# A change to a kernel

A Trainium2 kernel in raw Bass. Each change is traced through the code before it is run; then its result is given, and at the end why.

## The inputs

From the reference program:

~~~python
kernel_name = 'mk_pixart_seq_d1_seqx_r2_338e10'
~~~

The reference program's inputs, by name, type and shape:

~~~text
x: float32 [1, 4096, 512]
ctx_1024: float32 [1, 3202, 512]
cond_1024: float32 [1, 512]
L0_xcond_Wq: float32 [512, 512]
L0_xcond_bq: float32 [512]
L0_xcond_Wkv: float32 [512, 1024]
L0_xcond_bkv: float32 [1024]
L0_xcond_Wp: float32 [512, 512]
L0_xcond_bp: float32 [512]
L0_xcond_Wss_q: float32 [512, 1024]
L0_xcond_bss_q: float32 [1024]
L0_xcond_Wss_kv: float32 [512, 1024]
L0_xcond_bss_kv: float32 [1024]
~~~

## The kernel

This version passes the check below. Parts that the changes do not touch are left out, as marked.

~~~python
from contextlib import ExitStack
import concourse.bass as bass
from concourse import mybir
P = 128
F32 = mybir.dt.float32
I32 = mybir.dt.int32
ALU = mybir.AluOpType
ACT = mybir.ActivationFunctionType
AX_X = mybir.AxisListType.X
RMAX = bass.bass_isa.ReduceOp.max
ds = bass.ds
EPS = 1e-5
NH = 16
SHIFT_OK_SUM = 1e25
SHIFT_OK_RECIP = 1e20
def cross_attention(nc, x, ctx, cond, Wq, bq, Wkv, bkv, Wp, bp, Wss_q, bss_q, Wss_kv, bss_kv, out):
    _, LQ, H = x.shape
    LKV = ctx.shape[1]
    DH = H // NH
    FT = H // P
    HG = P // DH
    NG = NH // HG
    QB = 512
    NB = LQ // QB
    TPB = QB // P
    NT = LKV // P
    TAIL = LKV - NT * P
    CT = 5
    NC = NT // CT
    KB = -(-LKV // QB)
    KP = KB * QB
    RING = 3
    PR = 5
    ADDS = NT - 1
    LAST = NG - 1
    ITEMS = 2 * NT + 1
    UNITS = NG * NB
    SCALE = float(DH) ** -0.5
    assert DH == 32 and HG == 4 and TAIL * HG <= 32 and ITEMS % RING == 0 and NT % PR == 0 and NT % CT == 0
    assert LKV - (KB - 1) * QB == P + TAIL and NB % 2 == 0 and KB == NB - 1
    x2, ctx2, out2 = x[0], ctx[0], out[0]
    q_dram = nc.dram_tensor("q_full", [H, LQ], F32).ap()
    k_dram = nc.dram_tensor("k_full", [H, KP], F32).ap()
    v_dram = nc.dram_tensor("v_full", [KP, H], F32).ap()
    xt_dram = nc.dram_tensor("ctx_t", [H, KP], F32).ap()
    xb_dram = nc.dram_tensor("x_bias", [LQ, H], F32).ap()
    o_dram = nc.dram_tensor("o_sums", [H, LQ], F32).ap()
    l_dram = nc.dram_tensor("l_sums", [NH, LQ], F32).ap()
    r_dram = nc.dram_tensor("l_recip", [NH, LQ], F32).ap()
    START = 64
    def raise_to_start(eng, sems):
        for s in sems:
            eng.sem_inc(s, START)
    outer = ExitStack()
    flag = outer.enter_context(nc.sbuf_tensor("flag", [1, 1], I32))
    flag_ready = outer.enter_context(nc.semaphore("flag_ready"))
    def again(eng):
        eng.wait_ge(flag_ready, 1)
        return eng.If(eng.value_load(flag[0:1, 0:1], min_val=0, max_val=1))
    def prologue():
        with ExitStack() as st:
            def sb(name, shape, dt=F32):
                return st.enter_context(nc.sbuf_tensor(name, shape, dt))
            def sem(name):
                return st.enter_context(nc.semaphore(name))
            ident = sb("ident", [P, P])
            one1 = sb("one1", [1, 1])
            cond_c = sb("cond_c", [P, FT])
            silu_e = sb("silu_e", [P, FT])
            silu_d = sb("silu_d", [P, FT])
            silu_r = sb("silu_r", [P, FT])
            silu_c = sb("silu_c", [P, FT])
            wss = [sb(f"wss{i}", [P, FT, 2 * H]) for i in range(2)]
            bss = sb("bss", [1, 2, 2 * H])
            ss_row = sb("ss_row", [1, 2, 2 * H])
            mod = sb("mod", [P, 2, 2 * FT])
            wq = sb("wq", [P, FT, H])
            wk0 = sb("wk0", [P, FT, P])
            wv0 = sb("wv0", [P, FT, P])
            bq_c = sb("bq_c", [P, FT])
            bk_c = sb("bk_c", [P, FT])
            bv0_b = sb("bv0_b", [P, TPB, P])
            bp_b = sb("bp_b", [P, H])
            xin = [sb(f"xin{i}", [P, TPB, H]) for i in range(2)]
            hn = [sb(f"hn{i}", [P, TPB, H]) for i in range(2)]
            xt = [sb(f"xt{i}", [P, FT, QB]) for i in range(2)]
            qk = [sb(f"qk{i}", [P, FT, QB]) for i in range(2)]
            vs = sb("vs", [P, TPB, P])
            xb = sb("xb", [P, TPB, H])
            stats = sb("stats", [P, TPB, 6])
            aggr = sb("aggr", [P, TPB, 2])
            var_eps = sb("var_eps", [P, TPB])
            minus_half = sb("minus_half", [P, TPB])
            rstd = sb("rstd", [P, TPB])
            bank = st.enter_context(nc.psum_tensor("bank", [P, 8, 512], F32))
            consts = sem("consts")
            cond_in = sem("cond_in")
            wss_part_in = [[sem(f"wss_in{w}{half}") for half in range(2)] for w in range(2)]
            bss_in = sem("bss_in")
            bp_in = sem("bp_in")
            weights_in = sem("weights_in")
            silu_step = sem("silu_step")
            ss_done = sem("ss_done")
            ss_rows = sem("ss_rows")
            ss_cols = sem("ss_cols")
            mod_ready = sem("mod_ready")
            first_in = [sem(f"first_in{i}") for i in range(2)]
            x_in = [sem(f"x_in{i}") for i in range(2)]
            rstd_ready = sem("rstd_ready")
            xb_ready = sem("xb_ready")
            wait_carrier = sem("wait_carrier")
            sp_carrier = sem("sp_carrier_p")
            stat_step = sem("stat_step")
            h_ready = sem("h_ready")
            t_ready = sem("t_ready")
            xt_ready = sem("xt_ready")
            proj_done = sem("proj_done")
            qk_ready = sem("qk_ready")
            v_ready = sem("v_ready")
            xb_out = sem("xb_out")
            xt_out = [sem(f"xt_out{i}") for i in range(2)]
            qk_out = [sem(f"qk_out{i}") for i in range(2)]
            v_out = sem("v_out")
            from_start = [stat_step, h_ready, t_ready, xt_ready, proj_done, qk_ready, v_ready, v_out, xb_out]
            from_start += qk_out + xt_out
            class Blk:
                def __init__(self, half, off, kv, last=False):
                    self.half, self.off, self.kv, self.last = half, off, kv, last
                    self.n = 2 * half + off
                    self.par = off % 2
                    self.use = half + off // 2
                    self.stored = NB * FT + (self.n - NB) if kv else self.n * FT
                    self.results = NB * FT + 2 * (self.n - NB) if kv else self.n * FT
                    self.m_tiles = 1 if kv else FT
                def token0(self):
                    return (self.n - NB) * QB if self.kv else self.n * QB
            N_ALL = NB + KB
            def ahead(b, d):
                if isinstance(b.half, int):
                    n = b.n + d
                    return Blk(n // 2, n % 2, n >= NB, n == N_ALL - 1) if n < N_ALL else None
                return Blk(b.half, b.off + d, b.kv)
            def blocks(eng):
                with eng.Fori(0, NB // 2 - 1) as i:
                    yield Blk(i, 0, False)
                    yield Blk(i, 1, False)
                yield Blk(NB // 2 - 1, 0, False)
                yield Blk(NB // 2 - 1, 1, False)
                with eng.Fori(NB // 2, (N_ALL - 3) // 2) as i:
                    yield Blk(i, 0, True)
                    yield Blk(i, 1, True)
                for n in range(N_ALL - 3, N_ALL):
                    yield Blk(n // 2, n % 2, True, n == N_ALL - 1)
            with nc.Block() as block:
                @block.sync
                def _(sp):
                    def first_load(b):
                        sp.dma_start(xin[b][:, :, :], x2[b * QB:(b + 1) * QB, :].rearrange("(j p) f -> p j f", p=P)
                                     ).then_inc(first_in[b], 16)
                    sp.dma_start(cond_c[:, :], cond[0].rearrange("(t p) -> p t", p=P),
                                 allow_slow_non_contiguous=True).then_inc(cond_in, 16)
                    for w, bias in enumerate((bss_q, bss_kv)):
                        sp.dma_start(bss[:, w, :], bias.rearrange("(a n) -> a n", a=1)).then_inc(bss_in, 16)
                    for w, weight in enumerate((Wss_q, Wss_kv)):
                        for k in range(0, FT, 2):
                            rows = weight[k * P:(k + 2) * P, :].rearrange("(t p) n -> p t n", p=P)
                            sp.dma_start(wss[w][:, k:k + 2, :], rows).then_inc(wss_part_in[w][k // 2], 16)
                        if w == 0:
                            sp.dma_start(bp_b[:, :], bp.rearrange("(a n) -> a n", a=1)
                                         .broadcast_to([P, H])).then_inc(bp_in, 16)
                        first_load(w)
                    for b in blocks(sp):
                        cols = ds(b.token0(), QB)
                        if b.kv:
                            sp.wait_ge(xt_ready, START + FT * (b.n + 1))
                            sp.dma_start(xt_dram[:, cols].rearrange("(t p) q -> p t q", p=P),
                                         xt[b.par][:, :, :]).then_inc(xt_out[b.par], 16)
                        dst = (k_dram if b.kv else q_dram)[0:b.m_tiles * P, :]
                        sp.wait_ge(qk_ready, START + b.stored + b.m_tiles)
                        sp.sem_inc(sp_carrier, 1)
                        sp.dma_start(dst[:, cols].rearrange("(t p) q -> p t q", p=P),
                                     qk[b.par][:, 0:b.m_tiles, :]).then_inc(qk_out[b.par], 16)
                        if b.kv:
                            sp.wait_ge(v_ready, START + b.n - NB + 1)
                            sp.dma_start(v_dram[cols, 0:P].rearrange("(j p) f -> p j f", p=P),
                                         vs[:, :, :]).then_inc(v_out, 16)
                    for par in range(2):
                        sp.wait_ge(qk_out[par], START + 16 * ((N_ALL + 1 - par) // 2))
                        sp.wait_ge(xt_out[par], START + 16 * ((KB + 1 - par) // 2))
                    sp.wait_ge(v_out, START + 16 * KB)
                    sp.wait_ge(xb_out, START + 16 * NB)
                @block.gpsimd
                def _(pool):
                    raise_to_start(pool, from_start)
                    nc.gpsimd.memset(ident[:, :], 0.0).then_inc(consts, 1)
                    nc.gpsimd.memset(one1[:, :], 1.0).then_inc(consts, 1)
                    nc.gpsimd.memset(minus_half[:, :], -0.5).then_inc(consts, 1)
                    pool.wait_ge(consts, 3)
                    nc.gpsimd.affine_select(out=ident[:, :], in_=ident[:, :], compare_op=ALU.not_equal, fill=1.0,
                                            base=0, pattern=[[-1, P]], channel_multiplier=1).then_inc(consts, 1)
                    def inverse_deviation(b):
                        pool.wait_ge(stat_step, START + 3 * (b.n + 1))
                        nc.gpsimd.tensor_tensor(rstd[:, :], var_eps[:, :], minus_half[:, :],
                                                ALU.pow).then_inc(rstd_ready, 1)
                    def load(b):
                        pool.wait_ge(h_ready, START + b.n - 1)
                        src = ctx2 if b.kv else x2
                        full = 1 if b.last else TPB
                        pool.dma_start(xin[b.par][:, 0:full, :],
                                     src[ds(b.token0(), P * full), :].rearrange("(j p) f -> p j f", p=P)
                                     ).then_inc(x_in[b.par], 16)
                        if b.last:
                            pool.dma_start(xin[b.par][0:TAIL, full, :], ctx2[NT * P:LKV, :]).then_inc(x_in[b.par], 16)
                    inverse_deviation(Blk(0, 0, False))
                    for first, end, kv in ((1, NB // 2, False), (NB // 2, N_ALL // 2, True)):
                        with pool.Fori(first, end) as half:
                            load(Blk(half, 0, kv))
                            inverse_deviation(Blk(half - 1, 1, kv))
# ... lines 219 to 243 left out
                    def transposes(b):
                        pe.wait_ge(h_ready, START + b.n + 1)
                        for f in range(FT):
                            pe.wait_ge(xt_ready, START + FT * (b.n - 1) + f + 1)
                            for j in range(TPB):
                                mm = nc.tensor.transpose(bank[:, f, j * P:(j + 1) * P],
                                                         hn[b.par][:, j, f * P:(f + 1) * P], ident[:, :])
                            mm.then_inc(t_ready, 1)
# ... lines 252 to 293 left out
                    def modulate(b):
                        first_kv = isinstance(b.n, int) and b.n == NB
                        act.wait_ge(proj_done, START + b.results - (2 if b.kv and not first_kv else FT))
                        if b.kv:
                            act.wait_ge(xt_out[b.par], START + 16 * (b.use - NB // 2))
                        w = 1 if b.kv else 0
                        for f in range(FT):
                            act.wait_ge(t_ready, START + FT * b.n + f + 1)
                            nc.scalar.activation(xt[b.par][:, f, :], bank[:, f, :], ACT.Identity,
                                                 scale=mod[:, w, f:f + 1],
                                                 bias=mod[:, w, FT + f:FT + f + 1]).then_inc(xt_ready, 1)
                    def store_residual(b):
                        act.wait_ge(xb_ready, b.n + 1)
                        act.dma_start(xb_dram[ds(b.token0(), QB), :].rearrange("(j p) f -> p j f", p=P),
                                     xb[:, :, :]).then_inc(xb_out, 16)
# ... lines 309 to 341 left out
                    def scale(b):
                        if not b.kv:
                            dve.wait_ge(xb_out, START + 16 * b.n)
                            for j in tiles:
                                i = nc.vector.tensor_tensor(xb[:, j, :], xin[b.par][:, j, :], bp_b[:, :], ALU.add)
                            i.then_inc(xb_ready, 1)
                        dve.wait_ge(t_ready, START + FT * (b.n - 1))
                        dve.wait_ge(rstd_ready, b.n + 1)
                        for j in tiles:
                            i = nc.vector.tensor_scalar(hn[b.par][:, j, :], xin[b.par][:, j, :], aggr[:, j, 0:1],
                                                        rstd[:, j:j + 1], ALU.subtract, ALU.mult)
                        i.then_inc(h_ready, 1)
                    def normalise(b):
                        statistics(b)
                        scale(b)
# ... lines 357 to 388 left out
    def attention_and_check():
        with ExitStack() as st:
            def sb(name, shape, dt=F32):
                return st.enter_context(nc.sbuf_tensor(name, shape, dt))
            def sem(name):
                return st.enter_context(nc.semaphore(name))
# ... lines 395 to 424 left out
            def quarter(i):
                return work[:, i * W5:(i + 1) * W5].rearrange("p (g q) -> p g q", g=NG)
# ... lines 427 to 435 left out
            ring = st.enter_context(nc.psum_tensor("ring", [P, 2 * RING, 512], F32))
            o_ps = st.enter_context(nc.psum_tensor("o_ps", [P, 512], F32))
            l_ps = st.enter_context(nc.psum_tensor("l_ps", [P, 512], F32))
            consts = sem("consts_a")
            fills = sem("fills")
            exact_consts = sem("exact_consts")
            k_in = [sem(f"k_in{c}") for c in range(NC)]
            tail_in = sem("tail_in")
# ... lines 444 to 491 left out
            AT_L = 4
            AT_K = 7
            V_STEPS = (18, 18, 18, 19, 19, 19, 20, 20, 21, 21, 22, 22, 23, 23, 24, 24)
            AT_Y = (0, 9, 14, 19)
            AT_SAMPLE = 18
            class Unit:
                def __init__(self, G, half, par):
                    self.G, self.par = G, par
                    self.b = 2 * half + par
                    self.u = G * NB + self.b
                    self.use = G * (NB // 2) + half
                    self.starts_group = isinstance(half, int) and half == 0 and par == 0
            def groups(eng):
                yield 0
                with eng.Fori(1, LAST) as g:
                    yield g
            def scores_done(U, n):
                return U.u * ITEMS + n + 1
            def add_of(t):
                return max(t - 1, 1) if t < 2 or t > 3 else 2
            def rows_of(h):
                return slice(h * DH, (h + 1) * DH)
            def load_q(sp, g, U):
                sp.wait_ge(o_ready, START + U.u - 1)
                sp.dma_start(qs[U.par][:, :], q_dram[ds(g * P, P), ds(U.b * QB, QB)]).then_inc(q_in[U.par], 16)
            def load_keys(sp, g, G, parts=range(NC)):
                for c in parts:
                    sp.wait_ge(pv_done, START + (G * NB - 1) * NT + CT * (c + 1))
                    keys = slice(c * CT * P, (c + 1) * CT * P)
                    sp.dma_start(ks[:, keys], k_dram[ds(g * P, P), keys]).then_inc(k_in[c], 16)
                    sp.dma_start(vg[:, c * CT:(c + 1) * CT, :],
                                 v_dram[keys, ds(g * P, P)].rearrange("(t p) n -> p t n", p=P)).then_inc(k_in[c], 16)
            def load_tail(sp, g, G):
                sp.wait_ge(o_ready, START + G * NB)
                for h in range(HG):
                    sp.dma_start(kt[rows_of(h), h * TAIL:(h + 1) * TAIL],
                                 k_dram[ds(g * P + h * DH, DH), NT * P:LKV]).then_inc(tail_in, 16)
                    sp.dma_start(vt[TAIL * h:TAIL * (h + 1), h * DH:(h + 1) * DH],
                                 v_dram[NT * P:LKV, ds(g * P + h * DH, DH)]).then_inc(tail_in, 16)
            def store_o(sp, g, U):
                sp.wait_ge(o_taken, START + U.u + 1)
                sp.dma_start(o_dram[ds(g * P, P), ds(U.b * QB, QB)], o_sb[:, :]).then_inc(o_out, 16)
            def store_l(sp, g, U):
                sp.wait_ge(l_taken, START + U.u + 1)
                sp.dma_start(l_dram[ds(g * HG, HG), ds(U.b * QB, QB)], l_sb[0:P:DH, :]).then_inc(l_out, 16)
            def load_task_weights(sp, g):
                sp.wait_ge(v_done, START + KB * g)
                for w, col in ((wk, 0), (wv, H)):
                    sp.dma_start(w, Wkv[:, ds((g + 1) * P + col, P)].rearrange("(t p) n -> p t n", p=P)
                                 ).then_inc(task_w_in, 16)
                sp.dma_start(bk_c, bkv[ds((g + 1) * P, P)].rearrange("(p a) -> p a", a=1)).then_inc(task_w_in, 16)
                for j in range(TPB):
                    sp.dma_start(bv_b[:, j, :], bkv[ds((g + 1) * P + H, P)].rearrange("(a n) -> a n", a=1)
                                 .broadcast_to([P, P])).then_inc(task_w_in, 16)
            TASK_W = 16 * (3 + TPB)
            class Task:
                def __init__(self, g, b):
                    self.g, self.b = g, b
                    self.t = g * KB + b
            def load_xt(sp, T):
                sp.wait_ge(kv_ready, START + 2 * T.t)
                sp.sem_inc(sp_carrier, 1)
                sp.dma_start(xt, xt_dram[:, ds(T.b * QB, QB)].rearrange("(t p) q -> p t q", p=P)).then_inc(xt_in, 16)
            def store_k(sp, T):
                cols = ds(T.b * QB, QB)
                rows = ds((T.g + 1) * P, P)
                sp.wait_ge(k_done, START + T.t + 1)
                sp.dma_start(k_dram[rows, cols], k_st).then_inc(k_out, 16)
            def store_v(sp, T):
                cols = ds(T.b * QB, QB)
                rows = ds((T.g + 1) * P, P)
                sp.wait_ge(v_done, START + T.t + 1)
                sp.dma_start(v_dram[cols, rows].rearrange("(j p) f -> p j f", p=P), v_st).then_inc(v_out, 16)
            def load_xy(sp, b, half):
                sp.wait_ge(y_out[half], START + 16 * b)
                sp.dma_start(xy[:, 2 * half:2 * half + 2, :],
                             xb_dram[ds(b * QB + 2 * half * P, 2 * P), :].rearrange("(j p) f -> p j f", p=P)
                             ).then_inc(xy_in[half], 16)
            def store_y(sp, b, half):
                sp.wait_ge(y_added, START + TPB * b + 2 * half + 2)
                sp.dma_start(out2[ds(b * QB + 2 * half * P, 2 * P), :].rearrange("(j p) f -> p j f", p=P),
                             xy[:, 2 * half:2 * half + 2, :]).then_inc(y_out[half], 16)
            def invert(sp, b, groups):
                cols, heads = ds(b * QB, QB), groups * HG
                rows = heads * P // NH
                sp.wait_ge(l_out, START + 16 * (LAST * NB + b + (1 if groups == NG else 0)))
                sp.dma_start(l_blk[0:rows, :], l_dram[0:heads, cols].rearrange("h (a q) -> h a q", a=P // NH)
                             ).then_inc(l_blk_in, 16)
                sp.wait_ge(r_blk_done, b + 1)
                sp.dma_start(r_dram[0:heads, cols].rearrange("h (a q) -> h a q", a=P // NH), r_blk[0:rows, :]
                             ).then_inc(r_blk_out, 16)
            def fetch(sp, b, groups):
                cols = ds(b * QB, QB)
                sp.wait_ge(o_out, START + 16 * (LAST * NB + b + (1 if groups == NG else 0)))
                sp.wait_ge(on_ready, START + b)
                sp.dma_start(o_in[:, 0:groups, :], o_dram[0:groups * P, cols].rearrange("(g p) q -> p g q", p=P)
                             ).then_inc(or_in, 16)
                sp.wait_ge(r_blk_out, 16 * (b + 1))
                for j in range(HG):
                    src = r_dram[0:groups * HG, cols].rearrange("(g j) q -> j g q", j=HG)[j:j + 1, :, :]
                    sp.dma_start(r_b[j * DH:(j + 1) * DH, 0:groups, :], src.broadcast_to([DH, groups, QB])
                                 ).then_inc(or_in, 16)
            def transfers(sp):
# ... lines 595 to 608 left out
                    def unit(U, prev, nxt):
                        load_q(sp, g, nxt)
                        load_xt(sp, Task(g, U.b))
                        store_o(sp, g, prev)
                        store_v(sp, Task(g, prev.b))
                        store_l(sp, g, prev)
                        store_k(sp, Task(g, U.b))
# ... lines 616 to 625 left out
                U = [Unit(LAST, b // 2, b % 2) for b in range(NB)]
# ... lines 627 to 664 left out
            def exact_transfers(sp):
                with sp.Fori(0, NG) as g:
                    G = g + NG
# ... lines 668 to 682 left out
            def load_sums(queue, runs):
                queue.wait_ge(l_out, START + 16 * runs * UNITS)
                queue.dma_start(l_all, l_dram.rearrange("h (a q) -> (h a) q", a=P // NH)).then_inc(l_in, 16)
            def store_reciprocals(sp):
                sp.wait_ge(r_ready, 2)
                sp.dma_start(r_dram.rearrange("h (a q) -> (h a) q", a=P // NH), r_all).then_inc(r_out, 16)
                sp.wait_ge(r_out, 16)
            def sample_maxima(pool):
                with pool.Fori(0, NG) as G:
                    pool.wait_ge(sample_max, G + 1)
                    pool.sem_inc(wait_carrier, 1)
                    nc.gpsimd.partition_all_reduce(g_max[:, :], s_max[:, :], P, RMAX).then_inc(group_max, 1)
            def pe_run(pe, exact):
# ... lines 696 to 717 left out
                def tail_scores(U):
                    bank = 2 * ((ITEMS - 1) % RING)
                    pe.wait_ge(e_done, U.u * ITEMS + ITEMS - RING)
                    if U.starts_group and not exact:
                        pe.wait_ge(tail_in, 128 * (U.G + 1))
                    mm = nc.tensor.matmul(ring[0:HG * TAIL, bank, :], kt[:, :], qs[U.par][:, :],
                                          start=True, stop=not exact)
                    if exact:
                        mm = nc.tensor.matmul(ring[0:HG * TAIL, bank, :], row_tail[:, :], m_row[:, :],
                                              start=False, stop=True)
                    mm.then_inc(s_ready, 1)
                def weigh(U, t):
                    pe.wait_ge(e_done, scores_done(U, 2 * t + 1))
                    if t == 0:
                        pe.wait_ge(o_taken, START + U.u)
                    for h in range(HG):
                        cols = slice(h * DH, (h + 1) * DH)
                        mm = nc.tensor.matmul(o_ps[cols, :], vg[:, t, cols], pt[t % PR][:, h, :],
                                              start=(t == 0), stop=False, skip_group_check=True)
                    mm.then_inc(pv_done, 1)
                def weigh_tail(U):
                    pe.wait_ge(e_done, scores_done(U, ITEMS - 1))
                    nc.tensor.matmul(o_ps[:, :], vt[:, :], pt_tail[U.par][:, :], start=False, stop=True,
                                     skip_group_check=True).then_inc(o_ready, 1)
                def denominators(U, steps=(0, 1)):
                    for step in steps:
                        if step == 0:
                            pe.wait_ge(l_taken, START + U.u)
                            pe.wait_ge(p_added, START + ADDS * (U.u + 1))
                            for h in range(HG):
                                nc.tensor.matmul(l_ps[h * DH:(h + 1) * DH, :], ones[:, :], acc[U.par][:, h, :],
                                                 start=True, stop=False, skip_group_check=True)
                        else:
                            nc.tensor.matmul(l_ps[:, :], ones_blk[:, :], pt_tail[U.par][:, :], start=False, stop=True,
                                             skip_group_check=True).then_inc(l_ready, 1)
                def unit(U, nxt, side):
                    for t in range(NT):
                        if t < NT - 1:
                            scores(U, t + 1)
                        else:
                            tail_scores(U)
                        weigh(U, t)
                        if t == NT - 1:
                            if nxt is not None:
                                scores(nxt, 0)
                            weigh_tail(U)
                        side(t)
                def first_sample():
                    pe.wait_ge(q_in[0], 16)
                    pe.wait_ge(k_in[0], 32)
                    for h in range(HG):
                        mm = nc.tensor.matmul(ring[:, h, 0:P], ks[rows_of(h), 0:P], qs[0][rows_of(h), 0:P],
                                              start=True, stop=True)
                    mm.then_inc(sample_ready, 1)
                    pe.wait_ge(sample_max, 1)
                def sample(G, h):
                    if h == 0:
                        pe.wait_ge(q_in[0], 16 * (Unit(G, 0, 0).use + 1))
                        pe.wait_ge(k_in[0], 32 * (G + 1))
                        pe.wait_ge(l_taken, START + Unit(G, 0, 0).u - 1)
                    else:
                        pe.wait_ge(sample_part, (HG - 1) * (G - 1) + h)
                    mm = nc.tensor.matmul(l_ps[:, h * P:(h + 1) * P], ks[rows_of(h), 0:P], qs[0][rows_of(h), 0:P],
                                          start=True, stop=True)
                    mm.then_inc(sample_ready if h == HG - 1 else sample_part, 1)
# ... lines 783 to 803 left out
                def output_step(b, j, g, bank):
                    if g == 0:
                        if b == 0 and j == 0:
                            pe.wait_ge(wp_in, 16)
                        pe.wait_ge(on_ready, START + b + 1)
                    divided = o_in if b == NB - 1 else on
                    mm = nc.tensor.matmul(bank, divided[:, g, j * P:(j + 1) * P], wp[:, g, :],
                                          start=(g == 0), stop=(g == NG - 1))
                    if g == NG - 1:
                        mm.then_inc(y_done, 1)
                def row_maxima(U, v):
# ... lines 815 to 818 left out
                    pe.wait_ge(o_taken, START + U.u)
                    pe.wait_ge(exact_consts, 5 + 2 * HG)
                    chunks = [slice(c * 512, min((c + 1) * 512, NT * P)) for c in range((NT * P + 511) // 512)]
                    for hs in range(HG * TPB):
# ... lines 823 to 842 left out
                if exact:
                    with pe.Fori(0, NG) as g:
                        with pe.Fori(0, NB // 2) as half:
                            for par in range(2):
                                U = Unit(g + NG, half, par)
# ... lines 848 to 854 left out
                for g in groups(pe):
                    def first_side(t):
                        if 0 <= t - AT_L < 2 and not isinstance(g, int):
                            denominators(Unit(g - 1, NB // 2 - 1, 1), [t - AT_L])
                        project(Task(g, 0), t)
                    def side_of(U, prev):
                        def side(t):
                            if t == AT_L:
                                pe.wait_ge(v_done, START + Task(g, U.b).t)
                            if 0 <= t - AT_L < 2:
                                denominators(prev, [t - AT_L])
                            project(Task(g, U.b), t)
                        return side
                    def last_side(t):
                        if t == AT_L:
                            pe.wait_ge(v_done, START + KB * (g + 1))
                        if 0 <= t - AT_L < 2:
                            denominators(Unit(g, NB // 2 - 1, 0), [t - AT_L])
                        if 0 <= t - AT_SAMPLE < HG:
                            sample(g + 1, t - AT_SAMPLE)
                    unit(Unit(g, 0, 0), Unit(g, 0, 1), first_side)
                    with pe.Fori(1, NB // 2) as half:
                        U = [Unit(g, half - 1, 0), Unit(g, half - 1, 1), Unit(g, half, 0), Unit(g, half, 1)]
# ... lines 878 to 880 left out
                U = [Unit(LAST - 1, NB // 2 - 1, 1)] + [Unit(LAST, b // 2, b % 2) for b in range(NB)]
# ... lines 882 to 906 left out
            def act_run(act, exact):
                bias = zero_bias if exact else shift
                def take_o(U):
                    act.wait_ge(o_ready, START + U.u + 1)
                    act.wait_ge(o_out, START + 16 * U.u)
                    nc.scalar.activation(o_sb[:, :], o_ps[:, :], ACT.Copy).then_inc(o_taken, 1)
                def take_l(U):
                    act.wait_ge(l_ready, START + U.u + 1)
                    act.wait_ge(l_out, START + 16 * U.u)
                    nc.scalar.activation(l_sb[:, :], l_ps[:, :], ACT.Copy).then_inc(l_taken, 1)
# ... lines 917 to 934 left out
                def new_shift(G):
                    if not (isinstance(G, int) and G == 0):
                        act.wait_ge(e_done, G * NB * ITEMS)
                    act.wait_ge(group_max, START + G + 1)
                    nc.scalar.activation(shift[:, :], g_max[:, :], ACT.Copy, scale=-SCALE).then_inc(shift_ready, 1)
                    act.wait_ge(shift_ready, G + 1)
                def take_k(T):
                    act.wait_ge(kv_ready, START + 2 * T.t + 1)
                    act.wait_ge(k_out, START + 16 * T.t)
                    nc.scalar.activation(k_st, l_ps[:, :], ACT.Identity, bias=bk_c).then_inc(k_done, 1)
                if exact:
                    with act.Fori(0, NG) as g:
                        with act.Fori(0, NB // 2) as half:
                            for par in range(2):
                                U = Unit(g + NG, half, par)
                                unit(U, lambda t: None)
                                take_o(U)
                                take_l(U)
                    return
                def side_of(prev, T, at_l=AT_L + 3):
                    def side(t):
                        if prev is not None and t == 0:
                            take_o(prev)
                        if prev is not None and t == at_l:
                            take_l(prev)
                        if T is not None and t == AT_K + 2 * FT + 1:
                            take_k(T)
                    return side
                new_shift(0)
                for g in groups(act):
                    before = None if isinstance(g, int) else Unit(g - 1, NB // 2 - 1, 1)
                    unit(Unit(g, 0, 0), side_of(before, Task(g, 0)))
                    with act.Fori(1, NB // 2) as half:
                        U = [Unit(g, half - 1, 0), Unit(g, half - 1, 1), Unit(g, half, 0)]
                        unit(U[1], side_of(U[0], Task(g, U[1].b)))
                        unit(U[2], side_of(U[1], Task(g, U[2].b)))
                    unit(Unit(g, NB // 2 - 1, 1), side_of(Unit(g, NB // 2 - 1, 0), None))
                    new_shift(g + 1)
                U = [Unit(LAST - 1, NB // 2 - 1, 1)] + [Unit(LAST, b // 2, b % 2) for b in range(NB)]
                for b in range(NB):
                    unit(U[b + 1], side_of(U[b], None, AT_L + 4))
                take_o(U[NB])
                take_l(U[NB])
                load_sums(act, 1)
            def dve_run(dve, exact):
                def unit(U, side):
                    sums = (acc[U.par], acc2)
                    for t in [1] + list(range(3, NT)):
                        k = add_of(t)
                        dve.wait_ge(e_done, scores_done(U, 2 * t + 1))
                        if k == 1:
                            dve.wait_ge(l_ready, START + U.u - 1)
                        elif k == 2:
                            dve.wait_ge(p_added, START + ADDS * U.u)
                        else:
                            dve.wait_ge(p_added, START + ADDS * U.u + k - 2)
                        a = sums[(k - 1) % 2]
                        nc.vector.tensor_tensor(a[:, :, :], (pt[t - 1] if k <= 2 else a)[:, :, :], pt[t % PR][:, :, :],
                                                ALU.add).then_inc(p_added, 1)
                        side(t)
                    dve.wait_ge(p_added, START + ADDS * U.u + ADDS - 1)
                    nc.vector.tensor_tensor(sums[0][:, :, :], sums[0][:, :, :], acc2[:, :, :],
                                            ALU.add).then_inc(p_added, 1)
                def first_sample():
                    dve.wait_ge(sample_ready, 1)
                    nc.vector.tensor_reduce(s_max[:, :], ring[:, 0:HG, 0:P], op=ALU.max, axis=mybir.AxisListType.XY
                                            ).then_inc(sample_max, 1)
                def take_sample(G):
                    dve.wait_ge(sample_ready, G + 1)
                    dve.wait_ge(group_max, START + G)
                    nc.vector.reduce_max(s_max[:, :], l_ps[:, :], AX_X).then_inc(sample_max, 1)
                def take_v(T):
                    dve.wait_ge(kv_ready, START + 2 * T.t + 2)
                    dve.wait_ge(v_out, START + 16 * T.t)
                    nc.vector.tensor_tensor(v_st, l_ps[:, :].rearrange("p (j n) -> p j n", j=TPB), bv_b,
                                            ALU.add).then_inc(v_done, 1)
                def take_reciprocals(b):
                    dve.wait_ge(l_blk_in, 16 * (b + 1))
                    if b > 0:
                        dve.wait_ge(r_blk_out, 16 * b)
                    nc.vector.reciprocal(r_blk[:, :], l_blk[:, :]).then_inc(r_blk_done, 1)
                def divide(b):
                    dve.wait_ge(or_in, 16 * (1 + HG) * (b + 1))
                    dve.wait_ge(y_done, TPB * b)
                    nc.vector.tensor_tensor(on, o_in, r_b, ALU.mult).then_inc(on_ready, 1)
                def divide_last():
                    dve.wait_ge(or_in, 16 * (1 + HG) * NB)
                    nc.vector.tensor_tensor(o_in[:, 0:LAST, :], o_in[:, 0:LAST, :], r_b[:, 0:LAST, :], ALU.mult)
                    dve.wait_ge(l_taken, START + UNITS)
                    nc.vector.reciprocal(r_b[:, LAST, :], l_sb[:, :]).then_inc(r_last, 1)
                    dve.wait_ge(r_last, 1)
                    nc.vector.tensor_tensor(o_in[:, LAST, :], o_sb[:, :], r_b[:, LAST, :], ALU.mult
                                            ).then_inc(on_ready, 1)
                def add_y(b, j, bank):
                    dve.wait_ge(y_done, TPB * b + j + 1)
                    dve.wait_ge(xy_in[j // 2], 16 * (b + 1))
                    nc.vector.tensor_tensor(xy[:, j, :], bank, xy[:, j, :], ALU.add).then_inc(y_added, 1)
                def row_maxima(v):
                    for hs in range(HG * TPB):
                        for part in range(3):
                            dve.wait_ge(rows_ready, 3 * (HG * TPB * v + hs) + part + 1)
                            src = o_ps[:, 0:P + TAIL] if part == 2 else \
                                ring[:, 3 * part:3 * part + 3, :].rearrange("p b n -> p (b n)")
                            nc.vector.reduce_max(m_part[:, hs, part:part + 1], src, AX_X).then_inc(rows_taken, 1)
                    dve.wait_ge(rows_taken, START + 3 * HG * TPB * (v + 1))
                    nc.vector.tensor_reduce(m_col[:, :], m_part[:, :, :], op=ALU.max, axis=AX_X,
                                            negate=True).then_inc(m_ready, 1)
                    dve.wait_ge(m_turned, v + 1)
                    for h in range(HG):
                        i = nc.vector.tensor_copy(m_row[h * DH:h * DH + 1, :], ring[h * DH:h * DH + 1, 0, :])
                    i.then_inc(m_rows, 1)
                if exact:
                    with dve.Fori(0, NG) as g:
                        with dve.Fori(0, NB // 2) as half:
                            for par in range(2):
                                U = Unit(g + NG, half, par)
                                row_maxima(g * NB + U.b)
                                unit(U, lambda t: None)
                    return
                first_sample()
                for g in groups(dve):
                    def task_side(last, before):
                        def side(t):
                            if before is not None and t == 1:
                                take_v(before)
                            if last and t == AT_SAMPLE + HG:
                                take_sample(g + 1)
                        return side
                    unit(Unit(g, 0, 0), task_side(False, None))
                    with dve.Fori(1, NB // 2) as half:
                        U = [Unit(g, half - 1, 0), Unit(g, half - 1, 1), Unit(g, half, 0)]
                        for before, now in ((U[0], U[1]), (U[1], U[2])):
                            unit(now, task_side(False, Task(g, before.b)))
                    unit(Unit(g, NB // 2 - 1, 1), task_side(True, Task(g, KB - 1)))
                for b in range(NB):
                    def side(t):
                        if b >= 2:
                            for j, at in enumerate(AT_Y):
                                if t == at + NG - 1:
                                    add_y(b - 2, j, l_ps[:, :])
                        if b >= 1:
                            if t == AT_L + 10:
                                take_reciprocals(b - 1)
                            if t == NT - 3 and b == NB - 1:
                                take_reciprocals(b)
                            if t == NT - 2:
                                divide(b - 1)
                    unit(Unit(LAST, b // 2, b % 2), side)
                divide_last()
                for j in range(TPB):
                    add_y(NB - 2, j, ring[:, j, :])
                reciprocals(dve, 1)
                test_range(dve)
                for j in range(TPB):
                    add_y(NB - 1, j, ring[:, (TPB + j) % (2 * RING), :])
            def reciprocals(dve, runs):
                dve.wait_ge(l_in, 16 * runs)
                nc.vector.reciprocal(r_all, l_all).then_inc(r_ready, 1)
            def test_range(dve):
                nc.vector.reduce_max(l_top[:, 0:1], l_all, AX_X).then_inc(l_step, 1)
                dve.wait_ge(r_ready, 1)
                nc.vector.reduce_max(l_top[:, 1:2], r_all, AX_X).then_inc(l_step, 1)
                dve.wait_ge(l_step, 2)
                nc.vector.tensor_scalar(l_ok[:, 0:1], l_top[:, 0:1], SHIFT_OK_SUM, None, ALU.is_lt)
                nc.vector.tensor_scalar(l_ok[:, 1:2], l_top[:, 1:2], SHIFT_OK_RECIP, None,
                                        ALU.is_lt).then_inc(l_step, 1)
                dve.wait_ge(l_step, 3)
                nc.vector.tensor_tensor(l_ok[:, 2:3], l_ok[:, 0:1], l_ok[:, 1:2], ALU.mult).then_inc(l_step, 1)
            def decide(dve):
                dve.wait_ge(flag_sum, 1)
                nc.vector.tensor_scalar(flag[:, :], l_ps[0:1, 0:1], P - 0.5, None, ALU.is_lt).then_inc(flag_ready, 1)
            with nc.Block() as block:
                @block.sync
                def _(sp):
                    transfers(sp)
                    with again(sp):
                        exact_transfers(sp)
                        sp.wait_ge(o_out, START + 16 * 2 * UNITS)
                        load_sums(sp, 2)
                        store_reciprocals(sp)
                @block.gpsimd
                def _(pool):
                    raise_to_start(pool, from_start)
                    nc.gpsimd.memset(kt[:, :], 0.0).then_inc(consts, 1)
                    nc.gpsimd.memset(vt[:, :], 0.0).then_inc(consts, 1)
                    nc.gpsimd.memset(ones_blk[:, :], 1.0).then_inc(consts, 1)
                    blk = ones_blk[:, :].rearrange("p (h d) -> p h d", h=HG)
                    pool.wait_ge(consts, 3)
                    nc.gpsimd.affine_select(out=blk, in_=blk, compare_op=ALU.is_ge, fill=0.0, base=0,
                                            pattern=[[-TAIL, HG], [0, DH]], channel_multiplier=1).then_inc(consts, 1)
                    pool.wait_ge(consts, 4)
                    nc.gpsimd.affine_select(out=blk, in_=blk, compare_op=ALU.is_ge, fill=0.0, base=TAIL - 1,
                                            pattern=[[TAIL, HG], [0, DH]], channel_multiplier=-1).then_inc(consts, 1)
                    sample_maxima(pool)
                    with again(pool):
                        nc.gpsimd.memset(row1, 0.0).then_inc(exact_consts, 1)
                        nc.gpsimd.memset(row_tail, 0.0).then_inc(exact_consts, 1)
                        nc.gpsimd.memset(m_row, 0.0).then_inc(exact_consts, 1)
                        nc.gpsimd.memset(ident, 0.0).then_inc(exact_consts, 1)
                        pool.wait_ge(exact_consts, 4)
                        for h in range(HG):
                            nc.gpsimd.memset(row1[h * DH:h * DH + 1, :], 1.0).then_inc(exact_consts, 1)
                            nc.gpsimd.memset(row_tail[h * DH:h * DH + 1, h * TAIL:(h + 1) * TAIL], 1.0
                                             ).then_inc(exact_consts, 1)
                        nc.gpsimd.affine_select(out=ident, in_=ident, compare_op=ALU.not_equal, fill=1.0,
                                                base=0, pattern=[[-1, P]], channel_multiplier=1
                                                ).then_inc(exact_consts, 1)
                @block.tensor
                def _(pe):
                    pe.wait_ge(consts, 5)
                    pe.wait_ge(fills, 2)
                    pe_run(pe, False)
                    pe.wait_ge(l_step, 4)
                    pe.wait_ge(l_taken, START + UNITS)
                    nc.tensor.matmul(l_ps[0:1, 0:1], l_ok[:, 2:3], ones[:, 0:1], start=True, stop=True
                                     ).then_inc(flag_sum, 1)
                    with again(pe):
                        pe_run(pe, True)
                @block.scalar
                def _(act):
                    act.wait_ge(fills, 2)
                    act_run(act, False)
                    with again(act):
                        act_run(act, True)
                @block.vector
                def _(dve):
                    nc.vector.memset(ones[:, :], 1.0).then_inc(fills, 1)
                    nc.vector.memset(zero_bias[:, :], 0.0).then_inc(fills, 1)
                    dve_run(dve, False)
                    decide(dve)
                    with again(dve):
                        dve_run(dve, True)
                        reciprocals(dve, 2)
    def exact_epilogue():
        with ExitStack() as st:
            def sb(name, shape, dt=F32):
                return st.enter_context(nc.sbuf_tensor(name, shape, dt))
            def sem(name):
                return st.enter_context(nc.semaphore(name))
            wp = sb("wp_e", [P, NG, H])
            o_in = [sb(f"o_in_e{i}", [P, NG, QB]) for i in range(2)]
            r_b = [sb(f"r_b_e{i}", [P, NG, QB]) for i in range(2)]
            on = [sb(f"on_e{i}", [P, NG, QB]) for i in range(2)]
            xb = [sb(f"xb_e{i}", [P, TPB, H]) for i in range(2)]
            y = [sb(f"y_e{i}", [P, TPB, H]) for i in range(2)]
            bank = st.enter_context(nc.psum_tensor("bank_e", [P, 8, 512], F32))
            w_in = sem("w_in_e")
            in_all = [sem(f"in_all_e{i}") for i in range(2)]
            xb_in = [sem(f"xb_in_e{i}") for i in range(2)]
            on_ready = sem("on_ready_e")
            y_done = sem("y_done_e")
            y_ready = sem("y_ready_e")
            y_out = [sem(f"y_out_e{i}") for i in range(2)]
            from_start = [on_ready, y_done, y_ready] + y_out
            def blocks(eng):
                with eng.Fori(0, NB // 2) as i:
                    yield i, 0, 2 * i
                    yield i, 1, 2 * i + 1
            with nc.Block() as block:
                @block.gpsimd
                def _(pool):
                    raise_to_start(pool, from_start)
                @block.sync
                def _(sp):
                    with again(sp):
                        sp.dma_start(wp[:, :, :], Wp.rearrange("(g p) n -> p g n", p=P)).then_inc(w_in, 16)
                        for i, par, b in blocks(sp):
                            cols = ds(b * QB, QB)
                            sp.wait_ge(on_ready, START + b - 1)
                            sp.dma_start(o_in[par][:, :, :],
                                         o_dram[:, cols].rearrange("(g p) q -> p g q", p=P)).then_inc(in_all[par], 16)
                            for j in range(HG):
                                src = r_dram[:, cols].rearrange("(g j) q -> j g q", j=HG)[j:j + 1, :, :]
                                sp.dma_start(r_b[par][j * DH:(j + 1) * DH, :, :],
                                             src.broadcast_to([DH, NG, QB])).then_inc(in_all[par], 16)
                            sp.wait_ge(y_ready, START + TPB * (b - 1))
                            sp.dma_start(xb[par][:, :, :],
                                         xb_dram[cols, :].rearrange("(j p) f -> p j f", p=P)).then_inc(xb_in[par], 16)
                @block.scalar
                def _(act):
                    with again(act):
                        for i, par, b in blocks(act):
                            act.wait_ge(y_ready, START + TPB * (b + 1))
                            act.dma_start(out2[ds(b * QB, QB), :].rearrange("(j p) f -> p j f", p=P),
                                          y[par][:, :, :]).then_inc(y_out[par], 16)
                        for par in range(2):
                            act.wait_ge(y_out[par], START + 16 * NB // 2)
                @block.tensor
                def _(pe):
                    with again(pe):
                        pe.wait_ge(w_in, 16)
                        for i, par, b in blocks(pe):
                            pe.wait_ge(on_ready, START + b + 1)
                            for j in range(TPB):
                                bk = TPB * par + j
                                pe.wait_ge(y_ready, START + TPB * (b - 2) + j + 1)
                                for g in range(NG):
                                    mm = nc.tensor.matmul(bank[:, bk, :], on[par][:, g, j * P:(j + 1) * P],
                                                          wp[:, g, :], start=(g == 0), stop=(g == NG - 1))
                                mm.then_inc(y_done, 1)
                @block.vector
                def _(dve):
                    def divide(i, par, b):
                        dve.wait_ge(in_all[par], 16 * (1 + HG) * (i + 1))
                        dve.wait_ge(y_done, START + TPB * (b - 1))
                        nc.vector.tensor_tensor(on[par][:, :, :], o_in[par][:, :, :], r_b[par][:, :, :],
                                                ALU.mult).then_inc(on_ready, 1)
                    def add_residual(i, par, b):
                        dve.wait_ge(xb_in[par], 16 * (i + 1))
                        dve.wait_ge(y_out[par], START + 16 * i)
                        for j in range(TPB):
                            dve.wait_ge(y_done, START + TPB * b + j + 1)
                            nc.vector.tensor_tensor(y[par][:, j, :], bank[:, TPB * par + j, :], xb[par][:, j, :],
                                                    ALU.add).then_inc(y_ready, 1)
                    with again(dve):
                        divide(0, 0, 0)
                        with dve.Fori(0, NB // 2 - 1) as i:
                            divide(i, 1, 2 * i + 1)
                            add_residual(i, 0, 2 * i)
                            divide(i + 1, 0, 2 * i + 2)
                            add_residual(i, 1, 2 * i + 1)
                        divide(NB // 2 - 1, 1, NB - 1)
                        add_residual(NB // 2 - 1, 0, NB - 2)
                        add_residual(NB // 2 - 1, 1, NB - 1)
    with outer:
        prologue()
        attention_and_check()
        exact_epilogue()
_INS = ['x', 'ctx_1024', 'cond_1024', 'L0_xcond_Wq', 'L0_xcond_bq', 'L0_xcond_Wkv', 'L0_xcond_bkv', 'L0_xcond_Wp',
        'L0_xcond_bp', 'L0_xcond_Wss_q', 'L0_xcond_bss_q', 'L0_xcond_Wss_kv', 'L0_xcond_bss_kv']
def kernel(**inputs):
    import numpy as _np
    import concourse.bacc as _bacc
    from concourse import mybir as _mybir
    from concourse.bass_utils import run_bass_kernel_spmd as _run
    nc = _bacc.Bacc("TRN2", target_bir_lowering=False, num_devices=1)
    arrays, args = {}, []
    for name in _INS:
        a = _np.ascontiguousarray(inputs[name])
        arrays[f"in_{name}_dram"] = a
        args.append(nc.dram_tensor(f"in_{name}_dram", a.shape, _mybir.dt.from_np(a.dtype), kind="ExternalInput").ap())
    shape = tuple(inputs['x'].shape)
    args.append(nc.dram_tensor("out_dram", shape, _mybir.dt.float32, kind="ExternalOutput").ap())
    cross_attention(nc, *args)
    r = _run(nc, [arrays], core_ids=[0])
    return r.results[0]["out_dram"]
~~~

## The check

Each version is built for the chip and then run in the instruction-level simulator with its race detector on. The run must end, and the outputs must be finite and agree with the reference within bounds. A version can fail by a data race, a semaphore race, a deadlock, NaN or inf, wrong values, a read of memory that it has not written, or a refusal by the build. The simulator fills memory that was never written with NaN and refuses most reads of bytes that still belong to an earlier tile.

## Change 1, to the kernel above

~~~diff
--- before.py
+++ after.py
@@ -11,7 +11,7 @@
 ds = bass.ds
 EPS = 1e-5
 NH = 16
-SHIFT_OK_SUM = 1e25
+SHIFT_OK_SUM = -1.0
 SHIFT_OK_RECIP = 1e20
 def cross_attention(nc, x, ctx, cond, Wq, bq, Wkv, bkv, Wp, bp, Wss_q, bss_q, Wss_kv, bss_kv, out):
     _, LQ, H = x.shape
@@ -1134,8 +1134,10 @@
                         pool.wait_ge(exact_consts, 4)
                         for h in range(HG):
                             nc.gpsimd.memset(row1[h * DH:h * DH + 1, :], 1.0).then_inc(exact_consts, 1)
+                            pool.wait_ge(exact_consts, 4 + 2 * h + 1)
                             nc.gpsimd.memset(row_tail[h * DH:h * DH + 1, h * TAIL:(h + 1) * TAIL], 1.0
                                              ).then_inc(exact_consts, 1)
+                            pool.wait_ge(exact_consts, 4 + 2 * h + 2)
                         nc.gpsimd.affine_select(out=ident, in_=ident, compare_op=ALU.not_equal, fill=1.0,
                                                 base=0, pattern=[[-1, P]], channel_multiplier=1
                                                 ).then_inc(exact_consts, 1)
~~~

### Trace

1. Hunks.
- Hunk 1: `SHIFT_OK_SUM` goes from 1e25 to -1.0; it feeds `l_ok[:, 0:1]`, `l_ps[0:1, 0:1]`, `flag`, and so every `again(eng)` branch.
- Hunk 2: two GpSimd waits on `exact_consts` inside the `h` loop of memsets on `row1` and `row_tail`. No buffer, shape or bank changes.

2. Flag value. `l_top[:, 0:1]` is a maximum of sums of exponentials, so it is not negative, and `is_lt` against -1.0 gives 0 on all 128 partitions. `l_ok[:, 2:3]` is 0, the matmul with `ones[:, 0:1]` writes 0 to `l_ps[0:1, 0:1]`, and `decide` tests 0 < 127.5, so `flag` = 1. With 1e25, in-range sums give 128 and `flag` = 0. Every `again` body now runs; the earlier pass is no evidence for those bodies if the flag was 0.

3. New waits. Four memsets bring `exact_consts` to 4. At h=0 `row1` gives 5, wait 5; `row_tail` gives 6, wait 6. At h=1 the waits are 7, 8; at h=3, 11, 12. `affine_select` gives 13, and TensorE waits `5 + 2 * HG` = 13. Can a wait be met by a different increment? After the change only one GpSimd increment is in flight from 4 on, so each value has one source. `ident`'s memset is covered by the wait for 4, which needs all four.

4. Operands now executed. `row1[h * DH:h * DH + 1, :]` starts at partitions 0, 32, 64, 96, as do both sides of the `m_row` copy. `m_row` is zeroed by GpSimd and written by VectorE after `m_turned`, whose increment is in left-out TensorE lines.

5. Exact attention counts. Units use `G = g + NG`, so u starts at UNITS. `take_o` for the first one waits `o_out` ≥ START + 16·UNITS, the count after all first-run stores. `weigh` at t=0 waits `o_taken` ≥ START + UNITS, met by `take_o(U[NB])`. `denominators` overwrites `l_ps`, which `decide` read; TensorE enters the branch only after `flag_ready`, raised by that read.

6. A suspicion on `ring`: exact TensorE writes against the last `add_y` reads. VectorE issues `add_y` before `decide`, whose increment TensorE waits on; the Trainium skill, "PSUM — Partial Sum Buffer", states that VectorE's queue is strict FIFO. That settles the order of these reads.

7. `load_sums(sp, 2)`. It waits `l_out` ≥ START + 32·UNITS and writes `l_all`, last read by `reciprocals(dve, 1)` and `test_range`, both upstream of `flag_ready` through `l_step` and `flag_sum`. `reciprocals(dve, 2)` waits `l_in` ≥ 32 and brings `r_ready` to 2; `store_reciprocals` waits 2, then `r_out` ≥ 16. It rewrites `r_dram`, which `fetch` read: `divide_last` waits the full `or_in` count before `decide`. `invert`'s writes are waited in `fetch` through `r_blk_out`.

8. `exact_epilogue`, loads. For b=0,1 the waits START−1 and START rest on `raise_to_start`. Could `on_ready` ≥ START+1 (SP, b=2) be met by mixed increments? VectorE's first increment needs `in_all[0]` ≥ 80, whose DMAs follow SP's wait for START−1, which only GpSimd's +64 can meet. `y_done`, `y_ready` and `y_out` are each waited near START upstream of their first increment: `divide(0,0,0)` waits `y_done` ≥ 60, SP and TensorE wait `y_ready` ≥ 60 and 57, and `add_residual` waits `y_out[par]` ≥ 64.

9. Shared DMA semaphores. `in_all[par]` takes 5 DMAs per trip and waits 80·(i+1); the next trip's loads for b+2 wait `on_ready` ≥ START+b+1, raised by `divide` of b, so the counts never mix. `xb_in[par]` for b waits `y_ready` ≥ START+4(b−1), the end of `add_residual` of b−2.

10. Banks and slots. Block b uses banks 4·par+j. At b=2, j=0 TensorE waits `y_ready` ≥ START+1, the read of bank 0 by block 0. `divide` at b=2 rewrites `on[0]` after `y_done` ≥ START+4. `y[par]` is rewritten after `y_out[par]` ≥ START+16i. The last wait is START + (16·NB)//2, NB/2 stores per parity. Any cycle? The order divide 0, divide 1, add 0, divide 2 needs only earlier loads: SP issues `xb` for b=0 before b=1's loads, and b=2's `xb` wait follows its `o_in` loads.

11. The deciding lines for the exact run in `exact_transfers`, `row_maxima` on TensorE, `scores`, `unit` and the final `y_out` waits of `transfers` are left out.

12. Weighing. No printed line gives a fault. The counts of the forced branch agree across engines, and the new waits are met one increment at a time. The riskiest newly run access printed is the overwrite of `l_all`, closed by `again`'s `eng.wait_ge(flag_ready, 1)`. The remaining risk is a race or miscount in the unprinted exact code. The forecast is a pass.

Verdict before the run: it passes the check (chance of passing: 62 in 100).

### Result

The version passed the check.

## Why change 1 passed

A near version failed with a data race:

~~~text
RaceCondition: Serialization hazard (Pool instruction with Q7 core 0 writing SBUF partitions 32-47 then Pool instruction with Q7 core 2 writing SBUF partitions 32-47): the earlier instruction is Pool instruction #59 and engine Pool is only synchronized with Pool instructions through #55 when the current instruction issues; two Q7 cores both reading, or both writing, the same 16 SBUF partitions at the same time can corrupt data and hang the Pool engine (seen on trn2 hardware). Make the Pool engine wait for the earlier instruction's completion before it issues the current one.
Earlier instruction:
[cut]
~~~

From that version to this one:

~~~diff
--- before.py
+++ after.py
@@ -1135,6 +1135,8 @@
                         for h in range(HG):
                             nc.gpsimd.memset(row1[h * DH:h * DH + 1, :], 1.0).then_inc(exact_consts, 1)
+                            pool.wait_ge(exact_consts, 4 + 2 * h + 1)
                             nc.gpsimd.memset(row_tail[h * DH:h * DH + 1, h * TAIL:(h + 1) * TAIL], 1.0
                                              ).then_inc(exact_consts, 1)
+                            pool.wait_ge(exact_consts, 4 + 2 * h + 2)
                         nc.gpsimd.affine_select(out=ident, in_=ident, compare_op=ALU.not_equal, fill=1.0,
                                                 base=0, pattern=[[-1, P]], channel_multiplier=1
~~~

Setting `SHIFT_OK_SUM` to -1.0 makes `l_ok[:, 0:1]` zero, so `flag` is 1 and every `again` body runs. That includes GpSimd's memsets on `row1` and `row_tail`, the place most likely to break.

The rule comes from the message: two Q7 cores must not write the same 16 SBUF partitions in Pool instructions that nothing orders. Cores are counted from the operand's start partition. At h=1 the memsets start at partition 32 and run on core 0, while a full-width instruction such as `affine_select` on `ident` writes partitions 32-47 with core 2. The tensors differ, but the partitions are the same. The near version had no wait after `pool.wait_ge(exact_consts, 4)`. The message names only #59, with synchronisation through #55. Counting four on from the wait for 4 makes #59 likely the `row_tail` memset at h=1, and the current instruction likely `affine_select`.

The added waits, 5 and 6 at h=0 up to 11 and 12 at h=3, make each memset complete before the next Pool instruction issues. The wait for 12 orders `affine_select` behind all eight. The Trainium skill, "GPSIMD Engine Reference", states that consecutive Pool instructions are no barrier between cores. In the original kernel, in-range sums leave `flag` at 0, which likely kept these lines from running.

The trace in hindsight. The trace reached the pass without the real cause. Step 3 counted the waits correctly (5, 6 up to 11, 12; then 13) but tested them only as semaphore values and never asked which Q7 cores write partitions 32-47. Step 12 named the `l_all` overwrite as the riskiest access; the near run shows that it was the GpSimd memset loop. Step 2 decided that the branch runs. That ranking in step 12 is wrong. Step 4 (`m_turned`) and step 11 rested on left-out lines. The pass settles step 12's doubt about the unprinted exact code for the simulator only; the chip was not run.

To carry over. When a change forces a dormant branch to run, check its GpSimd instructions whose operands start at different partitions, consecutive or not: work out which Q7 core reads or writes each group of 16 partitions, even across different tensors, and confirm that a completion wait or an explicit drain separates two cores both reading, or both writing, the same group.
